# Two-layer image attention with relative positions and a gated expert MLP

A Trainium2 kernel in raw Bass, and a series of changes to it. Each change is traced through the code, then its result is given.

The kernel sends eight images through a layer-0 attention with relative-position terms, a causal layer-1 attention and a gated four-expert MLP, with the stages of neighbouring images overlapped. Each engine runs its own program, and semaphores order them: every one in `sems` starts at `START`, and `upto` turns an iteration, a stage and a count into the value to wait for. `qs_raw` holds the layer-0 query operand as two slots of two halves, 2048 fp32 words each per partition; `rel_raw`, 6 × 1024 words, lies over the first three of these four blocks. `relative` spills `rel_raw` to `scr_rel` and Pool's `lead_rows` copies its upper rows to `qa`, after which `load_pair` fills a slot with 17 DMAs, `PAIR_LOADS` = 272 increments. TensorE scores each pair over eight key tiles, while the `H` quarter held in each half, a high and a low block, is replaced once during the pair and counted on `turn_in`.

## The inputs

The reference program's inputs, by name, type and shape:

~~~text
x: float32 [8, 32, 32, 96]
L0_conv_qkv_w: float32 [96, 288]
L0_conv_qkv_b: float32 [288]
L0_conv_proj_w: float32 [96, 96]
L0_conv_proj_b: float32 [96]
L0_conv_rel_pos_h: float32 [63, 16]
L0_conv_rel_pos_w: float32 [63, 16]
L1_attn_w_attn: float32 [96, 288]
L1_attn_w_proj: float32 [96, 96]
L1_ffn_gate_w: float32 [96, 4]
L1_ffn_gate_b: float32 [4]
L1_ffn_w1: float32 [4, 96, 384]
L1_ffn_b1: float32 [4, 384]
L1_ffn_w2: float32 [4, 384, 96]
L1_ffn_b2: float32 [4, 96]
~~~

## The kernel

This version passes the check below. Parts that the changes do not touch are left out, as marked.

~~~python
from contextlib import ExitStack
import concourse.bass as bass
from concourse import mybir
F32 = mybir.dt.float32
F32R = mybir.dt.float32r
BF16 = mybir.dt.bfloat16
ALU = mybir.AluOpType
ACT = mybir.ActivationFunctionType
AX = mybir.AxisListType.X
B, HS, WS, C = 8, 32, 32, 96
T = HS * WS
NH, HD = 6, 16
P = 128
NT = T // P
HALF = 512
NC = T // HALF
PAIRS = NH // 2
NE, HID = 4, 384
HJ = HID // P
GROUP = C // 32
SCALE = HD ** -0.5
BIG = 1.0e30
WIN = 2 * HS - 1
QUARTERS, QROWS = 4, HS // 4
W_HI, MAX_ROW, W_LO, H_HI, H_LO, QK_ROWS = 0, HS - 1, HS, 2 * HS, 2 * HS + QROWS, 2 * HS + 2 * QROWS
S_PARTS = ((0, 2), (0, 3), (1, 2))
R_H_LO, R_W_LO, R_H_HI, R_W_HI = 0, HS, 2 * HS, 3 * HS
PAIR_LOADS = 16 * (2 * (4 + 3) + 3)
GN_EPS, LN_EPS, GATE_EPS = 1e-5, 1e-5, 1e-9
REL_STEP = 4
REL_FILLS = HS // (2 * REL_STEP)
ATT_FILLS = NH * NT
Q_SLOTS = (0, 0, 1, 1, 0, 2)
K_SLOTS = (0, 1, 0, 1, 2, 0)
C_ID, C_GRP, C_TIE, C_S1, C_S2, C_END = 0, 128, 224, 240, 241, 242
STAGES = ("p_gn", "p_qkv0", "gn", "attn1", "p_rel", "lead", "turn", "last_turn", "attn0", "qkv0", "attn0b", "norm", "mix")
LEAD = 6
QKV_AT = 2 * NT + 2
def max_cols(layer, t, kc):
    return max(0, min(HALF, (t + 1) * P - kc * HALF)) if layer else HALF
def max_steps(layer, heads):
    return [(h, t, kc) for h in heads for t in range(NT) for kc in range(NC) if max_cols(layer, t, kc)]
MAX_STEPS = {"attn0": max_steps(0, range(2, NH)), "attn1": max_steps(1, range(2, NH)), "lead": max_steps(0, range(2))}
PER_PAIR = [len(MAX_STEPS[s]) // (PAIRS - 1) for s in ("attn0", "attn1")]
LEAD_EARLY = 8
MAXES = [("max", i) for i in range(2 * NT)]
def seq(text):
    names = {"u": "up", "d": "down", "b": "back", "m": "max", "R": "rel", "H": "rhi", "L": "rlo", "v": "val0", "V": "val", "q": "qk"}
    return [(names.get(w.rstrip("0123456789"), w.rstrip("0123456789")), int(w.lstrip("abcdefghijklmnopqrstuvwxyzRHLV") or 0))
            for w in text.split()]
MIX = seq("gate gates u0 u1 R0 d0 H0 L0 H1 L1 v0 u2 d1 v1 ln den R1 u3 d2 u4 H2 L2 u5 res H3 d3 nrm L3 u6 d4 d5 tr R2 H4 L4 q0 q1 lev V0 "
# ... lines 52 to 62 left out
def parts(kind):
    return [p for p in ("rel", "a", "next_mix") if there(p, kind)]
def part_of(what):
    return "a" if what[0] in ("up", "down", "back", "gate", "gates") else "rel" if what[0] in ("rel", "rhi", "rlo", "val0") else "next_mix"
def steps(stage, kind):
    return [x for x in MIX if part_of(x) in parts(kind)]
def fills(stage, kind):
    return [x for x in steps(stage, kind) if x[0] in ("up", "max", "tmax", "res", "tr", "qk", "val", "val0")]
def by_act(what):
    return what[0] in ("up", "tr", "tmax", "val", "val0")
_ATT = {"attn0": 1, "attn1": 1}
_PROJ = {"norm": 1, "next_mix": 1}
_DEN = {"turn": 1, "next_mix": 1}
_GN = {"p_gn": 1, "gn": 1}
_LEVELS = {"next_mix": 2}
_QKV0 = {"p_qkv0": 2, "qkv0": 2}
_NORMS = {**_GN, **_PROJ}
INCS = {
# ... lines 81 to 116 left out
START = 2
def kind_of(it):
    if it is None:
        return "first"
    return "body" if not isinstance(it, int) else {0: "second", B - 2: "pre", B - 1: "last"}.get(it, "body")
def incs(sem, stage, kind):
    table = INCS[sem]
    if stage == "mix":
        return sum(table.get(p, 0) for p in parts(kind))
    return table.get(stage, 0) if there(stage, kind) else 0
def before(sem, stage, kind):
    return sum(incs(sem, s, kind) for s in STAGES[:STAGES.index(stage)])
def total(sem, kind):
    return before(sem, "mix", kind) + incs(sem, "mix", kind)
PER = {s: total(s, "body") for s in INCS}
def upto(sem, it, stage, n):
    kind = kind_of(it)
    here = START + before(sem, stage, kind) + n
    if it is None:
        return here
    here += total(sem, "first")
    if kind == "second":
        return here
    if kind == "last":
        return here + total(sem, "second") + (B - 3) * PER[sem] + total(sem, "pre")
    return it * PER[sem] + (total(sem, "second") - PER[sem] + here)
def att_t(layer, n):
    return ("attn0b", n - QKV_AT) if layer == 0 and n >= QKV_AT else (f"attn{layer}", n)
def att_m(layer, p):
    return ("attn1", p - 1) if layer else ("attn0", p - 1) if p else ("lead", 0)
def tile_at(layer, t):
    return t % NC * (NT // NC) + t // NC if layer else t
def next_layer0(it):
    return kind_of(it) in ("first", "second", "body")
def next_lead(it):
    return kind_of(it) != "last"
def t_slot(stage, n):
    return n % 2
def s_bank(stage, n):
    return n % 2
def q_from(layer, kt):
    return kt * P if layer else 0
def build(nc, x_tok, x_t, consts, hots, masks, w_qkv0, b_qkv0, w_p0, b_p0, rel_h, rel_w, w_qkv1, w_p1, gate_w, gate_b,
          w1, b1, w2, b2, out):
    with ExitStack() as ctx:
        def sb(name, shape, dt=F32):
            return ctx.enter_context(nc.sbuf_tensor(name, shape, dt))
        def ps(name, shape):
            return ctx.enter_context(nc.psum_tensor(name, shape, F32))
        sems = {n: ctx.enter_context(nc.semaphore(n)) for n in INCS}
# ... lines 167 to 214 left out
        const_in = ctx.enter_context(nc.semaphore("const_in"))
        setup = ctx.enter_context(nc.semaphore("setup"))
        first_in = ctx.enter_context(nc.semaphore("first_in"))
        ones_set = ctx.enter_context(nc.semaphore("ones_set"))
        first_x = ctx.enter_context(nc.semaphore("first_x"))
# ... lines 220 to 282 left out
        scr = nc.dram_tensor("scr", [C, 2, 3, T], BF16).ap()
        scr32 = nc.dram_tensor("scr32", [C, 4, T], F32).ap()
        scr_d = scr.rearrange("(h d) s l t -> d s l h t", d=HD)
        scr1 = nc.dram_tensor("scr1", [C, 2, 3, T], BF16).ap()
        scr1_d = scr1.rearrange("(h d) s l t -> d s l h t", d=HD)
        scr32_d = scr32.rearrange("(h d) s t -> d s h t", d=HD)
        scr_rel = nc.dram_tensor("scr_rel", [P, NH, T], F32).ap()
        loads = [
            (au[0:2 * HS, :], hots), (probs[:, 0, 0:2 * P], masks), (wqkv[1][:, :], w_qkv1),
            (wp[0][0:C, :], w_p0), (wp[0][C:C + 1, :], b_p0), (wp[1][:, :], w_p1), (gw[0:C, :], gate_w),
            (gw[C:C + 1, :], gate_b),
            (w1s[0:C, :].rearrange("c (e h) -> c e h", e=NE), w1.rearrange("e c h -> c e h")),
            (w1s[C:C + 1, :], b1), (w2s[:, :, :], w2.rearrange("e (j p) c -> p (e j) c", p=P)), (b2s[:, :], b2),
            (relf, rel_h), (relf_w, rel_w),
        ]
        w_hots = hots[HS:2 * HS - 1, :]
        loads += [(il[a + i:a + j, :], w_hots[i:j]) for a in (W_HI, W_LO) for i, j in ((0, 16), (16, WS - 1))]
        loads += [(il[a:a + QROWS, n * QROWS * WS:(n + 1) * QROWS * WS], hots[0:QROWS, 0:QROWS * WS])
                  for a in (H_HI, H_LO) for n in range(QUARTERS)]
        first_loads = [(cst[:, :], consts), (wqkv[0][0:C, :], w_qkv0), (wqkv[0][C:C + 1, :], b_qkv0)]
        n_setup, n_ones = 28, 8
        def quarter_rows(p, c, n):
            heads, rows = slice(2 * p, 2 * p + 2), slice(n * QROWS, (n + 1) * QROWS)
            return [(qs_raw[a:a + QROWS, p % 2, c], scr_rel[b:b + HS][rows, heads]) for a, b in ((H_HI, R_H_HI), (H_LO, R_H_LO))]
        block = ctx.enter_context(nc.Block())
        @block.sync
        def _(sp):
            for sem in sems.values():
                sp.sem_inc(sem, START)
            sp.dma_start(xg[0:C, :], x_t[0]).then_inc(first_x, 16)
            for dst, src in first_loads:
                sp.dma_start(dst, src).then_inc(first_in, 16)
            sp.wait_ge(ones_set, 2)
            for dst, src in loads:
                sp.dma_start(dst, src).then_inc(const_in, 16)
            def fill_slots(dst, src_d, s, slots, heads, done):
                for n, l in enumerate(slots):
                    sp.dma_start(dst[n * HD:(n + 1) * HD, heads, :], src_d[:, s, l, heads]).then_inc(done, 16)
            def gather(it, layer, p):
                sp.wait_ge(o_free, upto("o_free", it, f"attn{layer}", p + 1))
                for hh in range(2):
                    for c in range(NC):
                        h, j = 2 * p + hh, 32 * (2 * hh + c)
                        rows, cols = slice(h * HD, (h + 1) * HD), slice(c * HALF, (c + 1) * HALF)
                        a, b = (j + HD, j) if hh else (j, j + HD)
                        sp.dma_start(au[rows, cols], ot[a:a + HD, p, :]).then_inc(au_in, 16)
                        sp.dma_start(lb[rows, cols], ot[b:b + HD, p, :]).then_inc(au_in, 16)
            def spill_levels(it, st):
                sp.wait_ge(lvl3, upto("lvl3", it, st, 1))
                sp.dma_start(scr[:, 0], split[:, 0]).then_inc(spill_q, 16)
                sp.wait_ge(lvl3, upto("lvl3", it, st, 2))
                sp.dma_start(scr[:, 1, 0:2], split[:, 1, 0:2]).then_inc(spill_k, 16)
                sp.wait_ge(spill_q, upto("spill_q", it, st, 16))
                sp.wait_ge(spill_k, upto("spill_k", it, st, 16))
                fill_slots(qr, scr_d, 0, Q_SLOTS, slice(0, NH), qr_in)
            def spill_wide(it, st):
                sp.wait_ge(wide3, upto("wide3", it, st, 1))
                sp.dma_start(scr32[:, 0], rest_of[0]).then_inc(spill_q, 16)
                sp.dma_start(scr32[:, 1], raw_of[0]).then_inc(spill_q, 16)
                sp.wait_ge(wide3, upto("wide3", it, st, 2))
                sp.dma_start(scr32[:, 2], rest_of[1]).then_inc(spill_k, 16)
                sp.dma_start(scr32[:, 3], raw_of[1]).then_inc(spill_k, 16)
                sp.wait_ge(spill_q, upto("spill_q", it, st, 48))
                sp.wait_ge(spill_k, upto("spill_k", it, st, 48))
            def operands0():
                fill_slots(qa, scr_d, 0, Q_SLOTS[:4], slice(0, NH), ab_in)
                fill_slots(ka, scr_d, 1, K_SLOTS[:4], slice(0, NH), ab_in)
            def load_pair(p):
                heads, slot, done = slice(2 * p, 2 * p + 2), p % 2, pair_in[p % 2]
                for c in range(2):
                    sp.dma_start(qs_raw[W_HI:W_HI + WS, slot, c], scr_rel[R_W_HI:R_W_HI + WS, heads]).then_inc(done, 16)
                    sp.dma_start(qs_raw[W_LO:W_LO + WS, slot, c], scr_rel[R_W_LO:R_W_LO + WS, heads]).then_inc(done, 16)
                    for dst, src in quarter_rows(p, c, c):
                        sp.dma_start(dst, src).then_inc(done, 16)
                    for n, (q, _) in enumerate(S_PARTS):
                        a = QK_ROWS + n * HD
                        sp.dma_start(qs_raw[a:a + HD, slot, c], scr32_d[:, q, heads]).then_inc(done, 16)
                for n, (_, k) in enumerate(S_PARTS):
                    a = QK_ROWS + n * HD
                    sp.dma_start(ks_raw[a:a + HD, slot], scr32_d[:, k, heads]).then_inc(done, 16)
            def relative(it, st):
                sp.wait_ge(rel_free, upto("rel_free", it, st, incs("rel_free", st, kind_of(it))))
                sp.dma_start(scr_rel[:, 0:3], rel_raw[:, 0:3]).then_inc(spill_rel, 16)
                sp.dma_start(scr_rel[:, 3:NH], rel_raw[:, 3:NH]).then_inc(spill_rel, 16)
            def first_pairs(it, st):
                sp.wait_ge(spill_rel, upto("spill_rel", it, st, 32))
                sp.wait_ge(rel_lead_bf, upto("rel_lead_bf", it, st, NH))
                load_pair(0)
                load_pair(1)
            def slots1(it):
                sp.wait_ge(lvl3, upto("lvl3", it, "mix", 1))
                sp.dma_start(scr1[:, 0], split[:, 0]).then_inc(spill_q, 16)
                sp.wait_ge(lvl3_k1, upto("lvl3_k1", it, "mix", 1))
                sp.dma_start(scr1[:, 1], split[:, 1]).then_inc(spill_k, 16)
                sp.wait_ge(spill_q, upto("spill_q", it, "mix", 16))
                sp.wait_ge(rel_full, upto("rel_full", it, "mix", incs("rel_full", "mix", kind_of(it))))
                fill_slots(qr, scr1_d, 0, Q_SLOTS, slice(0, 2), l1_first)
                sp.wait_ge(spill_k, upto("spill_k", it, "mix", 16))
                fill_slots(kr, scr1_d, 1, K_SLOTS, slice(0, 2), l1_first)
                fill_slots(qr, scr1_d, 0, Q_SLOTS, slice(2, NH), l1_in)
                fill_slots(kr, scr1_d, 1, K_SLOTS, slice(2, NH), l1_in)
            def load_x(row):
                sp.dma_start(xg[0:C, :], x_t[row]).then_inc(xt_in, 16)
            def attention1(it):
                if next_layer0(it):
                    load_x(it + 2)
                if next_lead(it):
                    first_pairs(it - 1 if it else None, "mix")
                for p in range(PAIRS):
                    gather(it, 1, p)
            def attention0(it, row):
                sp.wait_ge(t_free, upto("t_free", it, "attn0", 0))
                sp.dma_start(x0[:, :, :], x_tok[row]).then_inc(x0_in, 16)
                st, n = att_t(0, 2 * NT - 1)
                sp.wait_ge(t_full, upto("t_full", it, st, n + 1))
                load_pair(2)
                gather(it, 0, 0)
                if next_layer0(it):
                    spill_levels(it, "qkv0")
                gather(it, 0, 1)
                if next_layer0(it):
                    sp.wait_ge(pair_in[0], upto("pair_a_in", it, "attn0", 2 * PAIR_LOADS))
                    spill_wide(it, "qkv0")
                if next_layer0(it):
                    operands0()
                gather(it, 0, 2)
                slots1(it)
                if next_layer0(it):
                    relative(it, "mix")
            def store(it, row):
                sp.wait_ge(y_free, upto("y_free", it, "mix", NE))
                sp.dma_start(out[row], x2[:, :, :]).then_inc(out_done, 16)
            sp.wait_ge(ta_free, upto("ta_free", None, "p_qkv0", 2))
            load_x(1)
            spill_levels(None, "p_qkv0")
            spill_wide(None, "p_qkv0")
            operands0()
            relative(None, "p_rel")
            first_pairs(None, "p_rel")
            attention0(None, 0)
            attention1(0)
            attention0(0, 1)
            store(0, 0)
            for it in range(1, B - 2):
                attention1(it)
                attention0(it, it + 1)
                store(it, it)
            attention1(B - 2)
# ... lines 431 to 437 left out
        def _(pe):
            mm = nc.tensor.matmul
            def take_t(it, stage, n):
                pe.wait_ge(t_free, upto("t_free", it, stage, n - 1))
                return psT[:, t_slot(stage, n), :]
# ... lines 443 to 452 left out
            def qk(layer, o, s):
                k, w, x = C + 1 - layer, wqkv[layer], (xg, xnt)[layer]
                for c in range(NC):
                    last = mm(o[0:C, c * HALF:(c + 1) * HALF], w[0:k, s * C:(s + 1) * C],
                              x[0:k, c * HALF:(c + 1) * HALF], start=True, stop=True)
                last.then_inc(t_full, 1)
            def val(layer, o, half):
                k, w, x = C + 1 - layer, wqkv[layer], (xg, xnt)[layer]
                for i in range(4):
                    t = 4 * half + i
                    last = mm(o[:, i * C:(i + 1) * C], x[0:k, t * P:(t + 1) * P], w[0:k, 2 * C:3 * C],
                              start=True, stop=True)
                last.then_inc(t_full, 1)
            def bias(it, stage, g):
                q_cols = qr[0:C, :, :].rearrange("c h (a b) -> c h a b", b=WS)
# ... lines 468 to 501 left out
            def transpose_max(it, layer, p):
                ms, n = att_m(layer, p)
                pe.wait_ge(rowmax, upto("rowmax", it, ms, n + 1))
                pe.wait_ge(m_free, upto("m_free", it, ms, n))
                mm(psM[0:2 * NT, 0:P], mrow[:, p % 2, :], ident, is_transpose=True, start=True,
                   stop=True).then_inc(m_full, 1)
            def attention(it, layer):
                st, v = f"attn{layer}", vs[layer]
                def scores(p, kt, hh, between):
                    h, q0, keys = 2 * p + hh, q_from(layer, kt), slice(kt * P, (kt + 1) * P)
                    ts, n = att_t(layer, (p * NT + kt) * 2 + hh)
# ... lines 513 to 517 left out
                    for c in range(NC):
# ... lines 519 to 527 left out
                        if c == NC - 1:
                            last.then_inc(t_full, 1)
                        between()
                def values(p, kt):
# ... lines 532 to 558 left out
                for p in range(PAIRS):
# ... lines 560 to 566 left out
                    def between():
                        points[0] += 1
                        until = min(len(ahead), len(ahead) * points[0] // (5 * (NT - 2)))
                        for stage, fill in ahead[sent[0]:until]:
                            if stage == "lead" and fill == 0:
                                pe.wait_ge(ab_in, upto("ab_in", it, "lead", 0))
                                pe.wait_ge(rel_lead_bf, upto("rel_lead_bf", it, "lead", 0))
                            max_scores(it, stage, fill)
                        sent[0] = until
                    if layer == 0:
                        pe.wait_ge(negmax_in, upto("negmax_in", it, st, 32 * p))
                        pe.wait_ge(pair_in[p % 2], upto(("pair_a_in", "pair_b_in")[p % 2], it, st, PAIR_LOADS * (p // 2 + 1)))
                    else:
                        pe.wait_ge(negmax_in, upto("negmax_in", it, st, 16 * p))
                    for kt in range(NT):
                        if layer == 0 and kt in (4, 6):
                            c = kt // 2 % 2
                            pe.wait_ge(turn_in[c], upto(("turn_a_in", "turn_b_in")[c], it, st, 32 * (p + 1)))
                        for hh in range(2):
                            scores(p, kt, hh, between)
# ... lines 587 to 628 left out
            def tr(it, stage, layer):
                pe.wait_ge(xn_tok_ready, upto("xn_tok_ready", it, stage, 1))
                o = take_mixed(it, stage, ("tr", layer))
                for t in range(NT):
                    last = mm(o[0:C, t * P:(t + 1) * P], xn_tok[:, t, :], ident, is_transpose=True, start=True,
                              stop=True)
                last.then_inc(t_full, 1)
            def gate_scores(it):
                pe.wait_ge(s_free, upto("s_free", it, "mix", 0))
                pe.wait_ge(m_free, upto("m_free", it, "mix", 0))
                for t in range(NT):
                    last = mm(psM[:, t * NE:(t + 1) * NE], xf[:, t * P:(t + 1) * P], gw[:, :], start=True, stop=True)
                last.then_inc(m_full, 1)
            def up(it, stage, n):
# ... lines 643 to 646 left out
                for c in range(NC):
                    last = mm(o[:, c * HALF:(c + 1) * HALF], w1s[:, a:a + P], xf[:, c * HALF:(c + 1) * HALF],
                              start=True, stop=True)
                last.then_inc(t_full, 1)
            def down(it, stage, n):
                x, j = divmod(n, HJ)
# ... lines 653 to 676 left out
            def first_maxima(it, stage, i):
                o, (h, t) = take_mixed(it, stage, ("max", i)), divmod(i, NT)
                q, k, rows, layer = qr, kr, C, 1
                for c in range(NC):
# ... lines 681 to 686 left out
                    if diagonal:
                        last = mm(o[:, c * HALF + n - P:c * HALF + n], ident_b[:, :], mask_q[:, :], start=False,
                                  stop=True)
                last.then_inc(t_full, 1)
            def mix(it):
                for what, n in steps("mix", kind_of(it)):
# ... lines 693 to 726 left out
            def first_rows(it, st):
                fs = fills(st, kind_of(it))
                reduced = len([f for f in fs[:fs.index(("max", 2 * NT - 1)) + 1] if not by_act(f)])
                pe.wait_ge(t_free, upto("t_free", it, st, reduced))
                o = take_mixed(it, st, ("tmax", 0))
                mm(o[0:2 * NT, 0:P], mrow[:, 0, :], ident, is_transpose=True, start=True, stop=True).then_inc(t_full, 1)
            def group_means(it, st):
                pe.wait_ge(gstat, upto("gstat", it, st, 1))
                mm(psM[0:C, 256:258], group, gst[:, :], start=True, stop=True).then_inc(gsum_full, 1)
# ... lines 736 to 743 left out
            def prologue():
                pe.wait_ge(first_in, 16 * len(first_loads))
                group_means(None, "p_gn")
                pe.wait_ge(ones_set, 3)
                next_qkv(None, "p_qkv0")
                group_means(None, "gn")
                pe.wait_ge(gsum_free, upto("gsum_free", None, "gn", 1))
                pe.wait_ge(const_in, 16 * len(loads))
                pe.wait_ge(setup, n_setup)
                pe.wait_ge(ones_set, n_ones)
                pe.wait_ge(qr_in, upto("qr_in", None, "p_rel", 0))
                for g in range(REL_FILLS):
                    bias(None, "p_rel", g)
                pe.wait_ge(ab_in, upto("ab_in", None, "lead", 0))
                pe.wait_ge(rel_lead_bf, upto("rel_lead_bf", None, "lead", 0))
                pe.wait_ge(rel_free, upto("rel_free", None, "lead", 0))
                for fill in range(len(MAX_STEPS["lead"])):
# ... lines 761 to 778 left out
            mix(B - 1)
        def rel_views(dst, base, g, u):
            j = 2 * HS * u
            o = psOM[j:j + 2 * HS, :, :].rearrange("p b (i r) -> p (b i) r", r=256)[:, :, 0:NH * HS]
# ... lines 783 to 788 left out
        def _(act):
            A = nc.scalar.activation
            def rstd_guess(it, stage, v, lnv, y):
                act.wait_ge(var_ready, upto("var_ready", it, stage, 1))
                A(lnv, v, ACT.Ln).then_inc(ln_var, 1)
                act.wait_ge(ln_var, upto("ln_var", it, stage, 1))
                A(y, lnv, ACT.Exp, scale=-0.5).then_inc(rs0, 1)
            def exp_table():
                nc.scalar.preload_act_table_set("natural_log_exp_and_others")
            def keep_qk(it, stage, s):
                if s == 0:
                    act.wait_ge(spill_q, upto("spill_q", it, stage, 0))
                    act.wait_ge(spill_k, upto("spill_k", it, stage, 0))
                act.wait_ge(t_full, upto("t_full", it, stage, s + 1))
                A(raw_of[s], psT[0:C, t_slot(stage, s), :], ACT.Copy,
                  scale=(1.0, SCALE)[s]).then_inc(r_free if stage == "qkv0" else t_free, 1)
            def levels_a(it, stage, s):
                n = fills(stage, kind_of(it)).index(("qk", s))
                if s == 0:
                    act.wait_ge(spill_q, upto("spill_q", it, stage, 0))
                    act.wait_ge(spill_k, upto("spill_k", it, stage, 0))
                act.wait_ge(t_full, upto("t_full", it, stage, n + 1))
                A(split[:, s, 0, :], psT[0:C, t_slot(stage, n), :], ACT.Copy, scale=(1.0, SCALE)[s]).then_inc(lvl1, 1)
            def keep_values(it, stage, layer, b):
                n = 2 + b if stage == "p_qkv0" else fills(stage, kind_of(it)).index(("val" if layer else "val0", b))
                act.wait_ge(t_full, upto("t_full", it, stage, n + 1))
                pairs = vs[layer][:, 4 * b:4 * b + 4].rearrange("p t g (s d) -> p (t g) s d", d=HD)
                A(pairs[:, :, 0:3:2], psT[:, t_slot(stage, n), 0:4 * C].rearrange("p (g s d) -> p g s d", s=2, d=HD),
                  ACT.Copy).then_inc(ta_free, 1)
            def levels_b(it, stage, s):
                fs = fills(stage, kind_of(it))
                freed = len([f for f in fs[:fs.index(("qk", s)) + 1] if not by_act(f)])
                act.wait_ge(t_free, upto("t_free", it, stage, freed))
                A(split[:, s, 1, :], res_of[s][0:C, :], ACT.Copy).then_inc(lvl2, 1)
            def neg_max(it, layer, p):
                ms, n = att_m(layer, p)
                act.wait_ge(m_full, upto("m_full", it, ms, n + 1))
                act.wait_ge(negmax_in, upto("negmax_in", it, ms, 16 * max(p - 2, 0) if layer else 0))
                A(negm[layer][:, p % 2, :], psM[0:2 * NT, 0:P], ACT.Copy, scale=-1.0).then_inc(m_free, 1)
                act.wait_ge(m_free, upto("m_free", it, ms, n + 1))
                if layer == 0:
                    act.wait_ge(pair_in[p % 2], upto(("pair_a_in", "pair_b_in")[p % 2], it, "attn0", PAIR_LOADS * (p // 2 + 1)))
                rows = [qr[C:C + 1, 2 * p:2 * p + 2, :]] if layer else [qs_raw[MAX_ROW:MAX_ROW + 1, p % 2, c] for c in range(2)]
                for row in rows:
                    act.dma_start(row.rearrange("o h (t q) -> o (h t) q", q=P),
                                  negm_raw[layer][:, p % 2, :]).then_inc(negmax_in, 16)
            def first_negated(it, st):
                fs = fills(st, kind_of(it))
                fill = fs.index(("tmax", 0))
                act.wait_ge(t_full, upto("t_full", it, st, fill + 1))
                act.wait_ge(negmax_in, upto("negmax_in", it, st, 0))
                A(negm[1][:, 0, :], psT[0:2 * NT, t_slot(st, fill), 0:P], ACT.Copy, scale=-1.0).then_inc(ta_free, 1)
# ... lines 841 to 843 left out
            def attention(it, layer):
                st = f"attn{layer}"
                def evacuate(p):
                    if layer == 0 and p == 0 and it is not None:
                        act.wait_ge(att_ready, upto("att_ready", it, "attn0", 0))
                    act.wait_ge(p_used, upto("p_used", it, st, 2 * NT * (p + 1)))
                    act.wait_ge(au_in, upto("au_in", it, st, 0))
                    A(ot[:, p, :], psO, ACT.Copy).then_inc(o_free, 1)
                if layer == 1:
                    exp_table()
                for p in range(PAIRS):
                    next_q = layer == 0 and next_layer0(it)
                    for kt in range(NT):
                        for hh in range(2):
                            n = (p * NT + kt) * 2 + hh
                            ts, m = att_t(layer, n)
                            act.wait_ge(t_full, upto("t_full", it, ts, m + 1))
                            act.wait_ge(p_used, upto("p_used", it, st, max(n - 3, 0)))
                            if layer == 0 and hh == 1 and kt in (1, 3):
                                for dst, src in quarter_rows(p, kt // 2, kt // 2 + 2):
                                    act.dma_start(dst, src).then_inc(turn_in[kt // 2], 16)
                            q0 = q_from(layer, kt)
                            A(probs[:, n % 4, q0:T], psT[:, t_slot(ts, m), q0:T], ACT.Exp).then_inc(t_free, 1)
                        if kt == 0 and p >= 1:
                            evacuate(p - 1)
                        if next_q and p == 1 and kt == 0:
                            for s in range(2):
                                keep_qk(it, "qkv0", s)
                        if kt == NT - 2 and p + 1 < PAIRS:
                            neg_max(it, layer, p + 1)
# ... lines 874 to 882 left out
            def den(it, stage):
                act.wait_ge(au_in, upto("au_in", it, stage, 0))
                act.wait_ge(lvl3, upto("lvl3", it, stage, 0))
                A(il[:, :], lb[:, :], ACT.Ln).then_inc(lnl, 1)
                act.wait_ge(lnl, upto("lnl", it, stage, 1))
                A(il[:, :], il[:, :], ACT.Exp, scale=-1.0).then_inc(il0, 1)
            def rel_high(it, stage, k):
                g, u = divmod(k, 2)
# ... lines 891 to 894 left out
                rows, cols = rel_views(rel, R_H_HI, g, u)
                A(rows[0], rows[1], ACT.Copy).then_inc(rel_lead, 1)
                A(cols[0], cols[1], ACT.Copy).then_inc(rel_lead, 1)
            def tr(it, stage, layer):
                n = fills(stage, kind_of(it)).index(("tr", layer))
                act.wait_ge(t_full, upto("t_full", it, stage, n + 1))
                A(xnt[0:C, :], psT[0:C, t_slot(stage, n), :], ACT.Copy).then_inc(ta_free, 1)
            def gelu(it, stage, n):
# ... lines 903 to 905 left out
                if done >= 0 and used % HJ == HJ - 1:
                    act.wait_ge(s_full, upto("s_full", it, stage, 2 * (done + 1)))
                elif done >= 0:
                    act.wait_ge(h_used, upto("h_used", it, stage, (HJ - 1) * done + used % HJ + 1))
                act.wait_ge(t_full, upto("t_full", it, stage, fill + 1))
                A(hbuf[:, n % 4, :], psT[:, t_slot(stage, fill), :], ACT.Gelu).then_inc(ta_free, 1)
            def expert_out(it, stage, x):
                i = x
                act.wait_ge(y_full, upto("y_full", it, stage, max(i - 1, 0)))
                for c in range(NC):
                    act.wait_ge(s_full, upto("s_full", it, stage, 2 * i + c + 1))
                    A(yts[x % 2][:, c * HALF:(c + 1) * HALF], psS[0:C, c, :], ACT.Identity,
                      bias=b2s[:, x:x + 1]).then_inc(s_free, 1)
# ... lines 919 to 954 left out
            rstd_guess(None, "gn", gm[:, 3:4], gm[:, 4:5], gm[:, 5:6])
            act.wait_ge(const_in, 16 * len(loads))
            act.wait_ge(setup, n_setup)
            act.wait_ge(ones_set, n_ones)
            for k in range(2 * REL_FILLS):
                rel_high(None, "p_rel", k)
# ... lines 961 to 974 left out
            den(B - 1, "turn")
            rstd_guess(B - 1, "norm", sm[:, 5, :], sm[:, 6, :], sm[:, 7, :])
            mix(B - 1)
        @block.gpsimd
        def _(pool):
            def level3(it):
                pool.wait_ge(lvl2, upto("lvl2", it, "mix", 1))
                nc.gpsimd.tensor_tensor(split[:, 0, 2, :], res_of[0][0:C, :], split[:, 0, 1, :],
                                        ALU.subtract).then_inc(lvl3, 1)
                pool.wait_ge(lvl3, upto("lvl3", it, "mix", 1))
            def operand_parts(it, stage):
                g, links = nc.gpsimd, [0]
                def link(ins):
                    links[0] += 1
                    ins.then_inc(lev_chain, 1)
                    pool.wait_ge(lev_chain, upto("lev_chain", it, stage, links[0]))
                for s in range(2):
                    if stage == "qkv0":
                        pool.wait_ge(r_free, upto("r_free", it, stage, s + 1))
                    else:
                        pool.wait_ge(t_free, upto("t_free", it, stage, s + 1))
                    link(g.tensor_copy(split[:, s, 0, :], raw_of[s]))
                    link(g.tensor_tensor(rest_of[s], raw_of[s], split[:, s, 0, :], ALU.subtract))
                    last = g.tensor_copy(split[:, s, 1, :], rest_of[s])
                    if s == 0:
                        link(last)
                        last = g.tensor_tensor(split[:, 0, 2, :], rest_of[0], split[:, 0, 1, :], ALU.subtract)
                    last.then_inc(lvl3, 1)
                pool.wait_ge(lvl3, upto("lvl3", it, stage, 2))
                for s in range(2):
                    high, low = rest_of[s].bitcast(F32R), raw_of[s].bitcast(F32R)
                    link(g.tensor_copy(high, raw_of[s]))
                    g.tensor_tensor(low, raw_of[s], rest_of[s], ALU.subtract).then_inc(wide3, 1)
                    pool.wait_ge(wide3, upto("wide3", it, stage, s + 1))
                assert links[0] == incs("lev_chain", stage, kind_of(it)), links
            def lead_rows(it, stage):
                pool.wait_ge(rel_lead, upto("rel_lead", it, stage, incs("rel_lead", stage, kind_of(it))))
                pool.wait_ge(s_full, upto("s_full", it, "lead" if it is None else "mix", 0))
                for h in range(NH):
                    nc.gpsimd.tensor_copy(qa[R_H_HI:P, h, :], rel_raw[R_H_HI:P, h, :]).then_inc(rel_lead_bf, 1)
                pool.wait_ge(rel_lead_bf, upto("rel_lead_bf", it, stage, NH))
            def den(it):
                g = nc.gpsimd
                pool.wait_ge(il0, upto("il0", it, "turn", 1))
                g.tensor_tensor(lb[:, :], lb[:, :], il[:, :], ALU.mult).then_inc(pool_chain, 1)
                pool.wait_ge(pool_chain, upto("pool_chain", it, "turn", 1))
                g.tensor_tensor(lb[:, :], lb[:, :], il[:, :], ALU.mult).then_inc(pool_chain, 1)
                g.tensor_tensor(att[0:C, :], il[:, :], il[:, :], ALU.add).then_inc(pool_chain, 1)
                pool.wait_ge(pool_chain, upto("pool_chain", it, "turn", 3))
                g.tensor_tensor(il[:, :], att[0:C, :], lb[:, :], ALU.subtract).then_inc(pool_chain, 1)
                pool.wait_ge(pool_chain, upto("pool_chain", it, "turn", 4))
                g.tensor_tensor(att[0:C, :], il[:, :], au[:, :], ALU.mult).then_inc(att_ready, 1)
            nc.gpsimd.memset(il[0:WS, :], 1.0).then_inc(ones_set, 1)
            nc.gpsimd.memset(il[WS:2 * WS, :], 0.0).then_inc(ones_set, 1)
            for ones in (xg[C:C + 1, :], xnt[C:C + 1, :], xf[C:C + 1, :], att[C:C + 1, :], kr[C:C + 1, :, :]):
                nc.gpsimd.memset(ones, 1.0).then_inc(ones_set, 1)
            pool.wait_ge(ones_set, n_ones - 1)
            nc.gpsimd.memset(qs_raw[:, 1, 1], 0.0).then_inc(ones_set, 1)
            operand_parts(None, "p_qkv0")
            lead_rows(None, "p_rel")
            operand_parts(None, "qkv0")
            level3(None)
            lead_rows(None, "mix")
            den(0)
            operand_parts(0, "qkv0")
            level3(0)
# ... lines 1041 to 1049 left out
        def _(dve):
            V = nc.vector
            done = [0]
            def ready(ins):
                done[0] += 1
                ins.then_inc(setup, 1)
                dve.wait_ge(setup, done[0])
            def constants():
                dve.wait_ge(const_in, 16 * len(loads))
                dve.wait_ge(first_in, 16 * len(first_loads))
                hot = au[0:2 * HS, :]
# ... lines 1061 to 1088 left out
            def link(it, stage, ins):
                key = (it, stage)
                count[key] = count.get(key, 0) + 1
                ins.then_inc(dve_chain, 1)
                dve.wait_ge(dve_chain, upto("dve_chain", it, stage, count[key]))
            def newton(it, stage, v, y, tmp, out):
                dve.wait_ge(rs0, upto("rs0", it, stage, 1))
                link(it, stage, V.tensor_tensor(tmp, y, y, ALU.mult))
                link(it, stage, V.tensor_tensor(tmp, tmp, v, ALU.mult))
                link(it, stage, V.tensor_scalar(tmp, tmp, -0.5, 1.5, ALU.mult, ALU.add))
                link(it, stage, V.tensor_tensor(out, y, tmp, ALU.mult))
# ... lines 1100 to 1122 left out
            def group_norm(it, st):
                newton(it, st, gm[:, 3:4], gm[:, 5:6], gm[:, 6:7], gm[:, 7:8])
                V.tensor_scalar(xg[0:C, :], xg[0:C, :], gm[:, 0:1], gm[:, 7:8], ALU.subtract,
                                ALU.mult).then_inc(xnt_gn, 1)
            def residual(it, stage, s):
                n = fills(stage, kind_of(it)).index(("qk", s))
                dve.wait_ge(lvl1, upto("lvl1", it, stage, s + 1))
                V.scalar_tensor_tensor(out=res_of[s][0:C, :], in0=psT[0:C, t_slot(stage, n), :],
                                       scalar=(1.0, SCALE)[s], in1=split[:, s, 0, :], op0=ALU.mult,
                                       op1=ALU.subtract).then_inc(t_free, 1)
# ... lines 1133 to 1145 left out
            def den(it, st):
                dve.wait_ge(il0, upto("il0", it, "turn" if st == "last_turn" else st, 1))
                link(it, st, V.tensor_tensor(lb[:, :], lb[:, :], il[:, :], ALU.mult))
                link(it, st, V.scalar_tensor_tensor(out=il[:, :], in0=lb[:, :], scalar=2.0, in1=il[:, :],
                                                op0=ALU.subtract, op1=ALU.mult))
                V.scalar_tensor_tensor(out=att[0:C, :], in0=il[:, :], scalar=-1.0, in1=au[:, :], op0=ALU.mult,
                                       op1=ALU.mult).then_inc(att_ready, 1)
            def res(it, st, layer):
                old, new = ((x0, x1), (x1, x2))[layer]
                new_b, old_b = (x[:, :, :].rearrange("p (b t) c -> p b (t c)", b=NC) for x in (new, old))
                if layer == 0:
                    dve.wait_ge(x0_in, upto("x0_in", it, st, 0))
                    n = fills(st, kind_of(it)).index(("res", layer))
                    dve.wait_ge(t_full, upto("t_full", it, st, n + 1))
                    o = psT[:, t_slot(st, n), :].rearrange("p (b r) -> p b r", b=NC)[:, :, 0:4 * C]
                    V.tensor_tensor(new_b, o, old_b, ALU.add).then_inc(t_free, 1)
# ... lines 1162 to 1193 left out
                def over(row):
                    return row.unsqueeze(2).to_broadcast([P, NT, NE])
# ... lines 1196 to 1199 left out
                def over(row):
                    return row.unsqueeze(2).to_broadcast([P, NT, NE])
# ... lines 1202 to 1236 left out
            def norm(it):
                res(it, "norm", 1)
                nrm(it, "norm", 1)
                for b in range(NC):
                    dve.wait_ge(s_full, upto("s_full", it, "norm", 2 + b + 1))
                    V.tensor_copy(xf[0:C, b * HALF:(b + 1) * HALF], psS[0:C, b, :]).then_inc(s_free, 1)
# ... lines 1243 to 1275 left out
            def attention1(it):
                per = PER_PAIR[1]
                maxima(it, "attn1", range(per))
                if next_layer0(it):
                    group_stats(it, "gn")
                    maxima(it, "attn1", range(per, per + 6))
                    group_var(it, "gn")
                    maxima(it, "attn1", range(per + 6, per + 22))
                    group_norm(it, "gn")
                    maxima(it, "attn1", range(per + 22, 2 * per))
                else:
                    maxima(it, "attn1", range(per, 2 * per))
                if next_lead(it):
                    maxima(it, "lead", range(len(MAX_STEPS["lead"])))
            def attention0(it):
                maxima(it, "attn0", range(2 * PER_PAIR[0]))
# ... lines 1292 to 1334 left out
def _hots(np):
    key = np.arange(T)
    return np.concatenate([key[None, :] // WS == np.arange(HS)[:, None],
                           key[None, :] % WS == np.arange(WS)[:, None]]).astype(np.float32)
def _masks(np):
    i, j = np.arange(P)[:, None], np.arange(P)[None, :]
    return np.concatenate([np.where(j > i, -BIG, 0), np.where(i > j, -BIG, 0)], 1).astype(np.float32)
def kernel(x, L0_conv_qkv_w, L0_conv_qkv_b, L0_conv_proj_w, L0_conv_proj_b, L0_conv_rel_pos_h, L0_conv_rel_pos_w,
# ... lines 1343 to 1346 left out
    def table(r):
        return np.tile(np.asarray(r)[::-1].T, (len(K_SLOTS), 1))
# ... lines 1349 to 1363 left out
    args = [nc.dram_tensor(n, a.shape, mybir.dt.from_np(a.dtype), kind="ExternalInput").ap()
            for n, a in arrays.items()]
    out = nc.dram_tensor("out", (B, P, NT, C), F32, kind="ExternalOutput").ap()
# ... lines 1367 to 1371 left out
~~~

## The check

Each version is built for the chip and then run in the instruction-level simulator with its race detector on. The run must end, and the outputs must be finite and agree with the reference within bounds. A version can fail by a data race (a PSUM bank conflict among them), a semaphore race, a deadlock, NaN or inf, wrong values, a read of memory that it has not written, or a refusal by the build. The simulator fills memory that was never written with NaN and refuses most reads of bytes that still belong to an earlier tile.

## Change 1, to the kernel above

~~~diff
--- before.py
+++ after.py
@@ -347,13 +347,16 @@
             def operands0():
                 fill_slots(qa, scr_d, 0, Q_SLOTS[:4], slice(0, NH), ab_in)
                 fill_slots(ka, scr_d, 1, K_SLOTS[:4], slice(0, NH), ab_in)
+            def quarter(p, c, n, done):
+                heads, rows = slice(2 * p, 2 * p + 2), slice(n * QROWS, (n + 1) * QROWS)
+                sp.dma_start(qs_raw[H_HI:H_HI + QROWS, p % 2, c], scr_rel[R_H_HI:R_H_HI + HS][rows, heads]).then_inc(done, 16)
+                sp.dma_start(qs_raw[H_LO:H_LO + QROWS, p % 2, c], scr_rel[R_H_LO:R_H_LO + HS][rows, heads]).then_inc(done, 16)
             def load_pair(p):
                 heads, slot, done = slice(2 * p, 2 * p + 2), p % 2, pair_in[p % 2]
                 for c in range(2):
-                    sp.dma_start(qs_raw[W_HI:W_HI + WS, slot, c], scr_rel[R_W_HI:R_W_HI + WS, heads]).then_inc(done, 16)
-                    sp.dma_start(qs_raw[W_LO:W_LO + WS, slot, c], scr_rel[R_W_LO:R_W_LO + WS, heads]).then_inc(done, 16)
-                    for dst, src in quarter_rows(p, c, c):
-                        sp.dma_start(dst, src).then_inc(done, 16)
+                    sp.dma_start(qs_raw[W_HI:W_HI + WS - 1, slot, c], scr_rel[R_W_HI:R_W_HI + WS - 1, heads]).then_inc(done, 16)
+                    sp.dma_start(qs_raw[W_LO:W_LO + WS - 1, slot, c], scr_rel[R_W_LO:R_W_LO + WS - 1, heads]).then_inc(done, 16)
+                    quarter(p, c, c, done)
                     for n, (q, _) in enumerate(S_PARTS):
                         a = QK_ROWS + n * HD
                         sp.dma_start(qs_raw[a:a + HD, slot, c], scr32_d[:, q, heads]).then_inc(done, 16)
~~~

The change shortens both W loads in `load_pair` from `WS` to `WS - 1` rows and issues the quarter loads there through a new helper `quarter`. Two things are to be checked: whether the `pair_in` increments of one `load_pair` still add up to `PAIR_LOADS`, and whether row `W_LO + WS - 1` of `qs_raw` holds written, finite data in every slot and half that the matmuls read.

Per half `c`, `load_pair` issues one `W_HI` load, one `W_LO` load, two DMAs inside `quarter(p, c, c, done)` and three from `S_PARTS`: seven. Two halves give 14, the three `ks_raw` loads make 17, and 17 × 16 = 272 is `PAIR_LOADS`. `quarter` names the rows, slot, half and source that `quarter_rows(p, c, c)` named, and `quarter_rows` stays defined for the Scalar queue. The sum is unchanged.

The W loads now fill rows 0-30 and 32-62. Row 31 is `MAX_ROW`, which `neg_max` writes; row 63 gets no load. In slot 0 and in slot 1 half 0 that row lies under `rel_raw`, where it is the last row of the `R_W_LO` block. `relative` spills all 128 rows behind `rel_free`, and `first_pairs` waits for that spill; the old `WS`-row load already fed that row of `rel_raw` to the matmuls, so it holds a finite relative term. In slot 1 half 1 it holds 0.0 from `memset(qs_raw[:, 1, 1], 0.0)`, the eighth `ones_set` increment, and TensorE waits for `n_ones` = 8. The staged one-hot row 63 of `il` also stays at its memset 0.0.

Verdict: it passes the check.

Result: the version passed the check.

## Change 2, on top of change 1

This one passes the check and is taken as given; later changes start from it.

~~~diff
--- before.py
+++ after.py
@@ -296,14 +296,11 @@
             (relf, rel_h), (relf_w, rel_w),
         ]
         w_hots = hots[HS:2 * HS - 1, :]
-        loads += [(il[a + i:a + j, :], w_hots[i:j]) for a in (W_HI, W_LO) for i, j in ((0, 16), (16, WS - 1))]
+        loads += [(il[a:a + WS - 1, :], w_hots) for a in (W_HI, W_LO)]
         loads += [(il[a:a + QROWS, n * QROWS * WS:(n + 1) * QROWS * WS], hots[0:QROWS, 0:QROWS * WS])
                   for a in (H_HI, H_LO) for n in range(QUARTERS)]
         first_loads = [(cst[:, :], consts), (wqkv[0][0:C, :], w_qkv0), (wqkv[0][C:C + 1, :], b_qkv0)]
         n_setup, n_ones = 28, 8
-        def quarter_rows(p, c, n):
-            heads, rows = slice(2 * p, 2 * p + 2), slice(n * QROWS, (n + 1) * QROWS)
-            return [(qs_raw[a:a + QROWS, p % 2, c], scr_rel[b:b + HS][rows, heads]) for a, b in ((H_HI, R_H_HI), (H_LO, R_H_LO))]
         block = ctx.enter_context(nc.Block())
         @block.sync
         def _(sp):
@@ -363,11 +360,14 @@
                 for n, (_, k) in enumerate(S_PARTS):
                     a = QK_ROWS + n * HD
                     sp.dma_start(ks_raw[a:a + HD, slot], scr32_d[:, k, heads]).then_inc(done, 16)
+            def turn_quarter(it, p, c):
+                st, n = att_t(0, (p * NT + 2 * c + 1) * 2 + 1)
+                sp.wait_ge(t_full, upto("t_full", it, st, n + 1))
+                quarter(p, c, c + 2, turn_in[c])
             def relative(it, st):
                 sp.wait_ge(rel_free, upto("rel_free", it, st, incs("rel_free", st, kind_of(it))))
                 sp.dma_start(scr_rel[:, 0:3], rel_raw[:, 0:3]).then_inc(spill_rel, 16)
                 sp.dma_start(scr_rel[:, 3:NH], rel_raw[:, 3:NH]).then_inc(spill_rel, 16)
-            def first_pairs(it, st):
                 sp.wait_ge(spill_rel, upto("spill_rel", it, st, 32))
                 sp.wait_ge(rel_lead_bf, upto("rel_lead_bf", it, st, NH))
                 load_pair(0)
@@ -389,23 +389,27 @@
             def attention1(it):
                 if next_layer0(it):
                     load_x(it + 2)
-                if next_lead(it):
-                    first_pairs(it - 1 if it else None, "mix")
                 for p in range(PAIRS):
                     gather(it, 1, p)
             def attention0(it, row):
                 sp.wait_ge(t_free, upto("t_free", it, "attn0", 0))
                 sp.dma_start(x0[:, :, :], x_tok[row]).then_inc(x0_in, 16)
+                turn_quarter(it, 0, 0)
+                turn_quarter(it, 0, 1)
                 st, n = att_t(0, 2 * NT - 1)
                 sp.wait_ge(t_full, upto("t_full", it, st, n + 1))
                 load_pair(2)
                 gather(it, 0, 0)
+                turn_quarter(it, 1, 0)
+                turn_quarter(it, 1, 1)
                 if next_layer0(it):
                     spill_levels(it, "qkv0")
                 gather(it, 0, 1)
                 if next_layer0(it):
                     sp.wait_ge(pair_in[0], upto("pair_a_in", it, "attn0", 2 * PAIR_LOADS))
                     spill_wide(it, "qkv0")
+                turn_quarter(it, 2, 0)
+                turn_quarter(it, 2, 1)
                 if next_layer0(it):
                     operands0()
                 gather(it, 0, 2)
@@ -421,7 +425,6 @@
             spill_wide(None, "p_qkv0")
             operands0()
             relative(None, "p_rel")
-            first_pairs(None, "p_rel")
             attention0(None, 0)
             attention1(0)
             attention0(0, 1)
@@ -829,8 +832,8 @@
                 act.wait_ge(negmax_in, upto("negmax_in", it, ms, 16 * max(p - 2, 0) if layer else 0))
                 A(negm[layer][:, p % 2, :], psM[0:2 * NT, 0:P], ACT.Copy, scale=-1.0).then_inc(m_free, 1)
                 act.wait_ge(m_free, upto("m_free", it, ms, n + 1))
-                if layer == 0:
-                    act.wait_ge(pair_in[p % 2], upto(("pair_a_in", "pair_b_in")[p % 2], it, "attn0", PAIR_LOADS * (p // 2 + 1)))
+                if layer == 0 and p == 0:
+                    act.wait_ge(spill_rel, upto("spill_rel", it, ms, 0))
                 rows = [qr[C:C + 1, 2 * p:2 * p + 2, :]] if layer else [qs_raw[MAX_ROW:MAX_ROW + 1, p % 2, c] for c in range(2)]
                 for row in rows:
                     act.dma_start(row.rearrange("o h (t q) -> o (h t) q", q=P),
@@ -862,9 +865,6 @@
                             ts, m = att_t(layer, n)
                             act.wait_ge(t_full, upto("t_full", it, ts, m + 1))
                             act.wait_ge(p_used, upto("p_used", it, st, max(n - 3, 0)))
-                            if layer == 0 and hh == 1 and kt in (1, 3):
-                                for dst, src in quarter_rows(p, kt // 2, kt // 2 + 2):
-                                    act.dma_start(dst, src).then_inc(turn_in[kt // 2], 16)
                             q0 = q_from(layer, kt)
                             A(probs[:, n % 4, q0:T], psT[:, t_slot(ts, m), q0:T], ACT.Exp).then_inc(t_free, 1)
                         if kt == 0 and p >= 1:
@@ -1008,14 +1008,12 @@
                     high, low = rest_of[s].bitcast(F32R), raw_of[s].bitcast(F32R)
                     link(g.tensor_copy(high, raw_of[s]))
                     g.tensor_tensor(low, raw_of[s], rest_of[s], ALU.subtract).then_inc(wide3, 1)
-                    pool.wait_ge(wide3, upto("wide3", it, stage, s + 1))
                 assert links[0] == incs("lev_chain", stage, kind_of(it)), links
             def lead_rows(it, stage):
                 pool.wait_ge(rel_lead, upto("rel_lead", it, stage, incs("rel_lead", stage, kind_of(it))))
                 pool.wait_ge(s_full, upto("s_full", it, "lead" if it is None else "mix", 0))
                 for h in range(NH):
                     nc.gpsimd.tensor_copy(qa[R_H_HI:P, h, :], rel_raw[R_H_HI:P, h, :]).then_inc(rel_lead_bf, 1)
-                pool.wait_ge(rel_lead_bf, upto("rel_lead_bf", it, stage, NH))
             def den(it):
                 g = nc.gpsimd
                 pool.wait_ge(il0, upto("il0", it, "turn", 1))
~~~

## Change 3, on top of change 2

~~~diff
--- before.py
+++ after.py
@@ -368,6 +368,7 @@
                 sp.wait_ge(rel_free, upto("rel_free", it, st, incs("rel_free", st, kind_of(it))))
                 sp.dma_start(scr_rel[:, 0:3], rel_raw[:, 0:3]).then_inc(spill_rel, 16)
                 sp.dma_start(scr_rel[:, 3:NH], rel_raw[:, 3:NH]).then_inc(spill_rel, 16)
+            def first_pairs(it, st):
                 sp.wait_ge(spill_rel, upto("spill_rel", it, st, 32))
                 sp.wait_ge(rel_lead_bf, upto("rel_lead_bf", it, st, NH))
                 load_pair(0)
@@ -389,6 +390,8 @@
             def attention1(it):
                 if next_layer0(it):
                     load_x(it + 2)
+                if next_lead(it):
+                    first_pairs(it - 1 if it else None, "mix")
                 for p in range(PAIRS):
                     gather(it, 1, p)
             def attention0(it, row):
@@ -1008,12 +1011,14 @@
                     high, low = rest_of[s].bitcast(F32R), raw_of[s].bitcast(F32R)
                     link(g.tensor_copy(high, raw_of[s]))
                     g.tensor_tensor(low, raw_of[s], rest_of[s], ALU.subtract).then_inc(wide3, 1)
+                    pool.wait_ge(wide3, upto("wide3", it, stage, s + 1))
                 assert links[0] == incs("lev_chain", stage, kind_of(it)), links
             def lead_rows(it, stage):
                 pool.wait_ge(rel_lead, upto("rel_lead", it, stage, incs("rel_lead", stage, kind_of(it))))
                 pool.wait_ge(s_full, upto("s_full", it, "lead" if it is None else "mix", 0))
                 for h in range(NH):
                     nc.gpsimd.tensor_copy(qa[R_H_HI:P, h, :], rel_raw[R_H_HI:P, h, :]).then_inc(rel_lead_bf, 1)
+                pool.wait_ge(rel_lead_bf, upto("rel_lead_bf", it, stage, NH))
             def den(it):
                 g = nc.gpsimd
                 pool.wait_ge(il0, upto("il0", it, "turn", 1))
~~~

The change takes the first two pair loads out of `relative` into `first_pairs`, called from `attention1`, and restores the Pool waits on `wide3` and `rel_lead_bf`. Two things are to be checked: whether the `spill_rel` and `rel_lead_bf` targets in `first_pairs` name the matching iteration's increments, and whether every `attention0` has a `load_pair(0)` and `load_pair(1)` issued before its `pair_in` waits.

`attention1(it)` calls `first_pairs(it - 1 if it else None, "mix")`, so iteration 0 names `None`. The `relative` call at the end of `attention0` with that same iteration issues two DMAs, 32 increments of `spill_rel`, and `lead_rows` adds `NH` = 6 to `rel_lead_bf`. The waits ask for 32 and `NH`, so the targets match.

In the prologue of the sync program `relative(None, "p_rel")` now ends after its two spills, and `attention0(None, 0)` follows. The first `load_pair(0)` stands in `attention1(0)`, behind it. TensorE, before pair 0 of layer 0, waits on `pair_in[0]` for `PAIR_LOADS * (p // 2 + 1)` = 272 increments, and none of those loads has been issued.

Sync meanwhile reaches `turn_quarter(it, 0, 0)`, which waits on `t_full` for score fill n = (0 + 1) × 2 + 1 = 3. TensorE issues no score before the loads; sync issues no pair load before the fourth score. ScalarE waits for score 0, and Pool waits for the `r_free` that ScalarE gives only in pair 1. The circle is closed.

Verdict: it deadlocks.

Result: the version deadlocked.

~~~text
DeadlockException: Deadlock detected!
simulate(): machine quiescent with 28 timeline(s) still parked — deadlock:
  core 0 I-12067: parked on SemWait { wait: SyncWait { sync_type: semaphore, id: 108, ant_name: Some("t_full"), wait_mode: sem_ge_imm, wait_value: Some(7), wait_reg: None }, receive_overhead_ns: 4 }
  core 0 I-15834: parked on SemWait { wait: SyncWait { sync_type: semaphore, id: 154, ant_name: Some("r_free"), wait_mode: sem_ge_imm, wait_value: Some(3), wait_reg: None }, receive_overhead_ns: 35 }
  core 0 I-15836: parked on DeviceAcquire { device: Engine { engine: Pool, component: WAIT_STAGE }, role: OTHER, parts: DeviceParts { mask: 65535, mode: 0 } }
  core 0 I-15838: parked on DeviceAcquire { device: Engine { engine: Pool, component: WAIT_STAGE }, role: OTHER, parts: DeviceParts { mask: 65535, mode: 0 } }
[cut]
~~~

## Change 4, on top of change 2

~~~diff
--- before.py
+++ after.py
@@ -301,6 +301,9 @@
                   for a in (H_HI, H_LO) for n in range(QUARTERS)]
         first_loads = [(cst[:, :], consts), (wqkv[0][0:C, :], w_qkv0), (wqkv[0][C:C + 1, :], b_qkv0)]
         n_setup, n_ones = 28, 8
+        def quarter_rows(p, c, n):
+            heads, rows = slice(2 * p, 2 * p + 2), slice(n * QROWS, (n + 1) * QROWS)
+            return [(qs_raw[a:a + QROWS, p % 2, c], scr_rel[b:b + HS][rows, heads]) for a, b in ((H_HI, R_H_HI), (H_LO, R_H_LO))]
         block = ctx.enter_context(nc.Block())
         @block.sync
         def _(sp):
@@ -368,6 +371,7 @@
                 sp.wait_ge(rel_free, upto("rel_free", it, st, incs("rel_free", st, kind_of(it))))
                 sp.dma_start(scr_rel[:, 0:3], rel_raw[:, 0:3]).then_inc(spill_rel, 16)
                 sp.dma_start(scr_rel[:, 3:NH], rel_raw[:, 3:NH]).then_inc(spill_rel, 16)
+            def first_pairs(it, st):
                 sp.wait_ge(spill_rel, upto("spill_rel", it, st, 32))
                 sp.wait_ge(rel_lead_bf, upto("rel_lead_bf", it, st, NH))
                 load_pair(0)
@@ -389,6 +393,8 @@
             def attention1(it):
                 if next_layer0(it):
                     load_x(it + 2)
+                if next_lead(it):
+                    first_pairs(it - 1 if it else None, "mix")
                 for p in range(PAIRS):
                     gather(it, 1, p)
             def attention0(it, row):
@@ -425,6 +431,7 @@
             spill_wide(None, "p_qkv0")
             operands0()
             relative(None, "p_rel")
+            first_pairs(None, "p_rel")
             attention0(None, 0)
             attention1(0)
             attention0(0, 1)
@@ -1008,12 +1015,14 @@
                     high, low = rest_of[s].bitcast(F32R), raw_of[s].bitcast(F32R)
                     link(g.tensor_copy(high, raw_of[s]))
                     g.tensor_tensor(low, raw_of[s], rest_of[s], ALU.subtract).then_inc(wide3, 1)
+                    pool.wait_ge(wide3, upto("wide3", it, stage, s + 1))
                 assert links[0] == incs("lev_chain", stage, kind_of(it)), links
             def lead_rows(it, stage):
                 pool.wait_ge(rel_lead, upto("rel_lead", it, stage, incs("rel_lead", stage, kind_of(it))))
                 pool.wait_ge(s_full, upto("s_full", it, "lead" if it is None else "mix", 0))
                 for h in range(NH):
                     nc.gpsimd.tensor_copy(qa[R_H_HI:P, h, :], rel_raw[R_H_HI:P, h, :]).then_inc(rel_lead_bf, 1)
+                pool.wait_ge(rel_lead_bf, upto("rel_lead_bf", it, stage, NH))
             def den(it):
                 g = nc.gpsimd
                 pool.wait_ge(il0, upto("il0", it, "turn", 1))
~~~

The change splits `first_pairs` out of `relative`, calls it in the prologue and in `attention1`, redefines `quarter_rows`, and restores the Pool waits on `wide3` and `rel_lead_bf`. Two things are to be checked: whether every `attention0` is preceded by exactly one `load_pair(0)` and one `load_pair(1)`, and whether those loads, now behind `store` and `load_x`, can issue without a wait cycle.

The prologue calls `first_pairs(None, "p_rel")` right before `attention0(None, 0)`. `attention1(it)` calls it wherever `next_lead(it)` holds, which excludes only iteration 7, and in the printed sequence each `attention1(it)` stands before `attention0(it, it + 1)`. The iterations named, `None` and 0 to 5, all satisfy `next_layer0`, so each has its `relative(it, "mix")` with 32 `spill_rel` increments and its 6 `rel_lead_bf` copies. Each `attention0` thus gets one 272-increment load of pair 0 and one of pair 1, and issues `load_pair(2)` itself.

Ahead of `first_pairs` the queue has `store`, waiting for `y_free` of `mix`, and `load_x`, which waits for nothing. TensorE asks for `pair_in` only in layer-0 attention, after that `mix` and the layer-1 attention; `neg_max` no longer asks for it, and for pair 0 waits for `spill_rel` instead. `lead_rows` waits on `rel_lead` and `s_full`, so `rel_lead_bf` needs neither the store nor the later gathers.

The restored Pool waits ask for increments of Pool instructions issued before them: `wide3` 1 and 2, `rel_lead_bf` 6. No printed line calls `quarter_rows`. The loads keep their `spill_rel` and `rel_lead_bf` waits in front of them, and they issue.

Verdict: it passes the check.

Result: the version passed the check.

## Change 5, on top of change 2

~~~diff
--- before.py
+++ after.py
@@ -984,7 +984,6 @@
                 pool.wait_ge(lvl2, upto("lvl2", it, "mix", 1))
                 nc.gpsimd.tensor_tensor(split[:, 0, 2, :], res_of[0][0:C, :], split[:, 0, 1, :],
                                         ALU.subtract).then_inc(lvl3, 1)
-                pool.wait_ge(lvl3, upto("lvl3", it, "mix", 1))
             def operand_parts(it, stage):
                 g, links = nc.gpsimd, [0]
                 def link(ins):
~~~

The change removes the Pool engine's wait on `lvl3` after the subtraction in `level3` that writes `split[:, 0, 2, :]`. Two things are to be checked: whether every later Pool instruction touching the bytes of `split` or `res_of[0]` is ordered behind that subtraction by another wait, and whether the `lvl3` counts awaited by `slots1` and the Scalar engine's `den` still imply its completion.

After `level3(None)` Pool runs `lead_rows(None, "mix")`, `den(0)` and `operand_parts(0, "qkv0")`. `den(0)` waits for `il0`, and ScalarE's `den` gives that only after its own wait on `lvl3` through the earlier `mix`. `operand_parts` waits for `r_free`, and `keep_qk` first waits for the `spill_q` that `slots1` issued behind `lvl3`. Reuse of these bytes stays ordered.

The increment hangs on the subtraction itself, so the counts awaited by `slots1` and by ScalarE's `den` still imply its completion.

What follows at once is `lead_rows`. Its copy covers partitions 64-127, while the subtraction covers 96 rows from partition 0. The cores divide an instruction's own rows by sixteens, so partitions 64-79 belong to core 4 in the subtraction and to core 0 in the copy. The Trainium skill's GPSIMD page says a core starts the next instruction once its own share is done. The waits on `rel_lead` and `s_full` are not raised by the subtraction. Core 0 can read partitions 64-79 while core 4 still reads them: an unordered pair, and a race although the bytes differ.

Verdict: it fails with a data race.

Result: the version failed with a data race.

~~~text
RaceCondition: Serialization hazard (Pool instruction with Q7 core 4 reading SBUF partitions 64-79 then Pool instruction with Q7 core 0 reading SBUF partitions 64-79): the earlier instruction is Pool instruction #42 and engine Pool is only synchronized with Pool instructions through #41 when the current instruction issues; two Q7 cores both reading, or both writing, the same 16 SBUF partitions at the same time can corrupt data and hang the Pool engine (seen on trn2 hardware). Make the Pool engine wait for the earlier instruction's completion before it issues the current one.
Earlier instruction:
I-15888 :  PL TensorTensor wait:S[lvl2]>=3 out=[dt.bfloat16@split_set+2048:[[6144, 96], [1, 1024]]] in=[dt.float32@au_set:[[1024, 96], [1, 1024]], dt.bfloat16@split_set+1024:[[6144, 96], [1, 1024]]] op=AluOpType.subtract  update:S[lvl3]++1
[cut]
~~~

## Change 6, on top of change 2

~~~diff
--- before.py
+++ after.py
@@ -1008,12 +1008,14 @@
                     high, low = rest_of[s].bitcast(F32R), raw_of[s].bitcast(F32R)
                     link(g.tensor_copy(high, raw_of[s]))
                     g.tensor_tensor(low, raw_of[s], rest_of[s], ALU.subtract).then_inc(wide3, 1)
+                    pool.wait_ge(wide3, upto("wide3", it, stage, s + 1))
                 assert links[0] == incs("lev_chain", stage, kind_of(it)), links
             def lead_rows(it, stage):
                 pool.wait_ge(rel_lead, upto("rel_lead", it, stage, incs("rel_lead", stage, kind_of(it))))
                 pool.wait_ge(s_full, upto("s_full", it, "lead" if it is None else "mix", 0))
                 for h in range(NH):
                     nc.gpsimd.tensor_copy(qa[R_H_HI:P, h, :], rel_raw[R_H_HI:P, h, :]).then_inc(rel_lead_bf, 1)
+                pool.wait_ge(rel_lead_bf, upto("rel_lead_bf", it, stage, NH))
             def den(it):
                 g = nc.gpsimd
                 pool.wait_ge(il0, upto("il0", it, "turn", 1))
@@ -1029,7 +1031,6 @@
             nc.gpsimd.memset(il[WS:2 * WS, :], 0.0).then_inc(ones_set, 1)
             for ones in (xg[C:C + 1, :], xnt[C:C + 1, :], xf[C:C + 1, :], att[C:C + 1, :], kr[C:C + 1, :, :]):
                 nc.gpsimd.memset(ones, 1.0).then_inc(ones_set, 1)
-            pool.wait_ge(ones_set, n_ones - 1)
             nc.gpsimd.memset(qs_raw[:, 1, 1], 0.0).then_inc(ones_set, 1)
             operand_parts(None, "p_qkv0")
             lead_rows(None, "p_rel")
~~~

The change restores the Pool waits on `wide3` and `rel_lead_bf` and removes the Pool wait on `ones_set` before the memset of `qs_raw[:, 1, 1]`. Two things are to be checked: whether that memset shares no bytes with an earlier memset that may still be running, and whether each remaining `ones_set` wait still covers the memsets its engine depends on.

The eight memsets write `il[0:WS, :]`, `il[WS:2 * WS, :]`, five one-row slices at partition `C` = 96, and `qs_raw[:, 1, 1]`. The last belongs to a different tensor from the other seven, so no byte is shared.

Each memset still adds one: 2 + 5 + 1 = `n_ones` = 8. Every Q7 core takes its instructions in order, so sync's wait for 2 covers both `il` memsets, TensorE's 3 adds `xg`, and 8 covers all.

The partitions remain. `il[WS:2 * WS, :]` spans 32 rows from partition 32, so core 0 writes 32-47 and core 1 writes 48-63. `qs_raw[:, 1, 1]` starts at partition 0, so there 32-47 belong to core 2. Core 2 has no rows in the `il` memset nor in the one-row memsets, and with the wait for `n_ones - 1` gone it begins the last memset at once. Cores 0 and 2 can then write partitions 32-47 together, which is a race. Core 6 meets core 0 at partition 96 in the same way, but the `il` memset is the earlier instruction in program order.

Verdict: it fails with a data race.

Result: the version failed with a data race.

~~~text
RaceCondition: Serialization hazard (Pool instruction with Q7 core 0 writing SBUF partitions 32-47 then Pool instruction with Q7 core 2 writing SBUF partitions 32-47): the earlier instruction is Pool instruction #6 and engine Pool is only synchronized with Pool instructions through #4 when the current instruction issues; two Q7 cores both reading, or both writing, the same 16 SBUF partitions at the same time can corrupt data and hang the Pool engine (seen on trn2 hardware). Make the Pool engine wait for the earlier instruction's completion before it issues the current one.
Earlier instruction:
I-15829 :  PL Memset out=[dt.float32@il_set+32768:[[1024, 32], [1, 1024]]] mode=Const constant=0  update:S[ones_set]++1
Current instruction:
[cut]
~~~

## Change 7, on top of change 2

~~~diff
--- before.py
+++ after.py
@@ -369,7 +369,6 @@
                 sp.dma_start(scr_rel[:, 0:3], rel_raw[:, 0:3]).then_inc(spill_rel, 16)
                 sp.dma_start(scr_rel[:, 3:NH], rel_raw[:, 3:NH]).then_inc(spill_rel, 16)
                 sp.wait_ge(spill_rel, upto("spill_rel", it, st, 32))
-                sp.wait_ge(rel_lead_bf, upto("rel_lead_bf", it, st, NH))
                 load_pair(0)
                 load_pair(1)
             def slots1(it):
@@ -1008,12 +1007,14 @@
                     high, low = rest_of[s].bitcast(F32R), raw_of[s].bitcast(F32R)
                     link(g.tensor_copy(high, raw_of[s]))
                     g.tensor_tensor(low, raw_of[s], rest_of[s], ALU.subtract).then_inc(wide3, 1)
+                    pool.wait_ge(wide3, upto("wide3", it, stage, s + 1))
                 assert links[0] == incs("lev_chain", stage, kind_of(it)), links
             def lead_rows(it, stage):
                 pool.wait_ge(rel_lead, upto("rel_lead", it, stage, incs("rel_lead", stage, kind_of(it))))
                 pool.wait_ge(s_full, upto("s_full", it, "lead" if it is None else "mix", 0))
                 for h in range(NH):
                     nc.gpsimd.tensor_copy(qa[R_H_HI:P, h, :], rel_raw[R_H_HI:P, h, :]).then_inc(rel_lead_bf, 1)
+                pool.wait_ge(rel_lead_bf, upto("rel_lead_bf", it, stage, NH))
             def den(it):
                 g = nc.gpsimd
                 pool.wait_ge(il0, upto("il0", it, "turn", 1))
~~~

The change removes the sync queue's `rel_lead_bf` wait ahead of the pair loads in `relative` and restores the Pool waits on `wide3` and `rel_lead_bf`. Two things are to be checked: whether `load_pair` cannot write bytes of `qs_raw` that `lead_rows` still reads through `rel_raw`, and whether every matmul reading `qa[R_H_HI:P]` still waits for all `NH` copies.

`lead_rows` copies `rel_raw[R_H_HI:P, h, :]`, partitions 64-127, for six heads; head 0 is words 0-1023 of each partition. `load_pair(0)` first writes slot 0 half 0 of `qs_raw`, words 0-2047 of the same storage. Its W loads touch rows 0-30 and 32-62, below the copy. Next, `quarter(p, c, c, done)` writes `qs_raw[H_HI:H_HI + QROWS, p % 2, c]`, partitions 64-71, onto words that the head-0 copy reads.

Sync now passes on `rel_free` and `spill_rel`. The first says that `rel_raw` is filled, the second that its 32 spill increments have landed. Both concern other accesses than Pool's reads. `lead_rows` starts on `rel_lead` and runs beside the spill. The restored `rel_lead_bf` wait sits on Pool behind the copies and holds back no DMA. The first quarter load can overwrite row 64 before the head-0 copy has read it: a write after read without order.

The other place holds: TensorE waits on `rel_lead_bf` through stage `lead`, all `NH` copies, before its first lead fill. That wait stands on TensorE and does not hold back the sync queue's loads.

Verdict: it fails with a data race.

Result: the version failed with a data race.

~~~text
RaceCondition: Single-core race (core 0)
WRITE(qs) without proper synchronization with prior op READ(qs) which is Pool instruction #25, but this WRITE is only synchronized with Pool instructions through #24. The current op is SDMA packets on HWDGE queue of SP (qSPDynamicHW) engines 0,1,2,3,4,5,6,7 (#53 on engine 0).
Prior Instruction I-15854 :  PL TensorCopy wait:S[s_full]>=2 out=[dt.bfloat16@qa_set+393216:[[6144, 64], [1, 1024]]] in=[dt.float32@qs_set+524288:[[8192, 64], [1, 1024]]]  update:S[rel_lead_bf]++1
Current Instruction I-172 :  SP DMACopy out=[dt.float32@qs_set+524288:[[8192, 8], [1, 2048]]] in=[dt.float32@scr_rel_set+393216:[[6144, 8], [1, 2048]]] queue=qSPDynamicHW mode=Copy oob_is_err=True cce_op=AluOpType.bypass single_packet=False ant_dge_precooked=True  update:S[pair_a_in]+=16
~~~
